# A change to a kernel

A Trainium2 kernel in Tile. Each change is traced through the code before it is run; then its result is given, and at the end why.

## The inputs

The reference program's inputs, by name, type and shape:

~~~text
L0_attn_hidden_states: float32 [16, 512, 256]
L0_attn_W_in: float32 [256, 1024]
L0_attn_conv_w: float32 [4, 512]
L0_attn_conv_b: float32 [512]
L0_attn_W_x: float32 [512, 48]
L0_attn_W_dt: float32 [16, 512]
L0_attn_b_dt: float32 [512]
L0_attn_A_log: float32 [512, 16]
L0_attn_D: float32 [512]
L0_attn_W_out: float32 [512, 256]
L0_ffn_w_gate: float32 [704, 256]
L0_ffn_w_up: float32 [704, 256]
L0_ffn_w_down: float32 [256, 704]
L1_attn_Wq: float32 [256, 256]
L1_attn_bq: float32 [256]
L1_attn_Wk: float32 [256, 256]
L1_attn_bk: float32 [256]
L1_attn_Wv: float32 [256, 256]
L1_attn_bv: float32 [256]
L1_attn_Wo: float32 [256, 256]
L1_attn_bo: float32 [256]
L1_ffn_base_w: float32 [256, 256]
L1_ffn_base_b: float32 [256]
L1_ffn_lora_A: float32 [256, 8]
L1_ffn_lora_B: float32 [8, 8, 256]
L1_ffn_router_w: float32 [8, 256]
L1_ffn_router_b: float32 [8]
~~~

## The kernel

This version passes the check below. Parts that the changes do not touch are left out, as marked.

~~~python
from contextlib import ExitStack
import concourse.bass as bass
import concourse.tile as tile
from concourse import mybir
from concourse._compat import with_exitstack
from concourse.masks import make_identity
F32 = mybir.dt.float32
BF16 = mybir.dt.bfloat16
AF = mybir.ActivationFunctionType
ALU = mybir.AluOpType
AX = mybir.AxisListType
PSUM = bass.MemoryType.PSUM
P = 128
NB, SEQ, D = 16, 512, 256
NC4 = SEQ // P
KD = D // P
DFF = 704
KF = 6
BLK = 16
DI = 512
NDC = DI // P
NS = 16
DTR = 16
DCONV = 4
NH, HD = 16, 16
NE, NR = 8, 8
NX = NE * NR + 1
EPS = 1e-5
MASKED = -1e30
@with_exitstack
def macaron_kernel(
    ctx: ExitStack,
    tc: tile.TileContext,
# ... lines 34 to 61 left out
):
    nc = tc.nc
    const = ctx.enter_context(tc.tile_pool(name="const", bufs=1))
    lnp = ctx.enter_context(tc.tile_pool(name="ln", bufs=2))
    ident = const.tile([P, P], F32, name="ident")
    make_identity(nc, ident)
    ones = const.tile([1, P], F32, name="ones")
    nc.gpsimd.memset(ones, 1.0)
    eps = const.tile([P, 1], F32, name="eps")
    nc.gpsimd.memset(eps, EPS)
    xs = []
    for b in range(NB):
        xb = const.tile([P, NC4, D], F32, name=f"x{b}", tag=f"x{b}")
        xs.append(xb)
    def load_x(b):
        nc.sync.dma_start(out=xs[b], in_=hidden[b].rearrange("(c p) d -> p c d", p=P))
    def store_x(b):
        nc.sync.dma_start(out=out[b].rearrange("(c p) d -> p c d", p=P), in_=xs[b])
    def layernorm(b):
        x = xs[b]
        st = lnp.tile([P, NC4, 6], F32, name="st", tag="st")
        mv = lnp.tile([P, NC4, 2], F32, name="mv", tag="mv")
        for c in range(NC4):
            nc.vector.bn_stats(out=st[:, c, :], in_=x[:, c, :])
            nc.vector.bn_aggr(out=mv[:, c, :], in_=st[:, c, :])
        sd = lnp.tile([P, NC4], F32, name="sd", tag="sd")
        nc.scalar.activation(sd, mv[:, :, 1], AF.Sqrt, bias=eps)
        rs = lnp.tile([P, NC4], F32, name="rs", tag="rs")
        nc.vector.reciprocal(rs, sd)
        xh = lnp.tile([P, NC4, D], F32, name="xh", tag="xh")
        for c in range(NC4):
            nc.vector.tensor_scalar(
                xh[:, c, :], x[:, c, :], mv[:, c, 0:1], rs[:, c : c + 1],
                op0=ALU.subtract, op1=ALU.mult,
            )
        return xh
    def transpose_seq(xh, dst, psum_pool, tag):
        for k in range(KD):
            pt = psum_pool.tile([P, SEQ], F32, name="pt", tag=tag)
            for c in range(NC4):
                nc.tensor.transpose(
                    pt[:, c * P : (c + 1) * P], xh[:, c, k * P : (k + 1) * P], ident
                )
            nc.scalar.copy(dst[:, k, :], pt)
    def quantise(pool, src, dst, n):
# ... lines 107 to 109 left out
        sc = pool.tile([P, nb], F32, name="sc", tag="q_sc")
# ... lines 111 to 114 left out
        ri = pool.tile([P, nb], F32, name="ri", tag="q_ri")
        nc.vector.reciprocal(ri, sc)
        sg = pool.tile([P, n], F32, name="sg", tag="q_sg")
# ... lines 118 to 122 left out
        v = pool.tile([P, n], F32, name="v", tag="q_v")
# ... lines 124 to 128 left out
        hi = pool.tile([P, n], F32, name="hi", tag="q_hi")
        lo = pool.tile([P, n], F32, name="lo", tag="q_lo")
# ... lines 131 to 137 left out
        nc.gpsimd.tensor_tensor(dst, hi, sg, op=ALU.mult)
    def ffn_weights(wpool):
        wgT = wpool.tile([P, KD, DFF], F32, name="wgT")
        wuT = wpool.tile([P, KD, DFF], F32, name="wuT")
        wdT = wpool.tile([P, KF, D], F32, name="wdT")
        with tc.tile_pool(name="wq", bufs=1) as wq, tc.tile_pool(
            name="wq_ps", bufs=2, space=PSUM
        ) as wps:
            nfull = DFF // P
            rest = DFF - nfull * P
            for src, dst in ((w_gate, wgT), (w_up, wuT)):
                raw = wq.tile([P, KF, D], F32, name="raw", tag="raw", bufs=2)
                nc.vector.memset(raw[:, nfull, :], 0.0)
                nc.sync.dma_start(
                    out=raw[:, :nfull, :],
                    in_=src[: nfull * P, :].rearrange("(c p) k -> p c k", p=P),
                )
                nc.sync.dma_start(out=raw[:rest, nfull, :], in_=src[nfull * P :, :])
                q = wq.tile([P, KF, D], F32, name="q", tag="q", bufs=2)
                quantise(
                    wq, raw.rearrange("p c k -> p (c k)"),
                    q.rearrange("p c k -> p (c k)"), KF * D,
                )
                for k in range(KD):
                    for c0, c1 in ((0, 4), (4, KF)):
                        pt = wps.tile([P, 4, P], F32, name="pt", tag="pt")
                        for c in range(c0, c1):
                            nc.tensor.transpose(
                                pt[:, c - c0, :], q[:, c, k * P : (k + 1) * P], ident
                            )
                        w = min(c1 * P, DFF) - c0 * P
                        nc.scalar.copy(
                            dst[:, k, c0 * P : c0 * P + w],
                            pt.rearrange("p c f -> p (c f)")[:, :w],
                        )
            raw = wq.tile([P, KD, DFF], F32, name="rawd", tag="raw", bufs=2)
            nc.sync.dma_start(out=raw, in_=w_down.rearrange("(c p) k -> p c k", p=P))
            q = wq.tile([P, KD, DFF], F32, name="qd", tag="q", bufs=2)
            quantise(
                wq, raw.rearrange("p c k -> p (c k)"),
                q.rearrange("p c k -> p (c k)"), KD * DFF,
            )
            for f in range(KF):
                fw = min(P, DFF - f * P)
                pt = wps.tile([P, 4, P], F32, name="pt", tag="pt")
                for c in range(KD):
                    nc.tensor.transpose(
                        pt[:fw, c, :], q[:, c, f * P : f * P + fw], ident
                    )
                nc.scalar.copy(
                    wdT[:fw, f, :].rearrange("p (c m) -> p c m", c=KD), pt[:fw, :KD, :]
                )
        return wgT, wuT, wdT
    def ffn_phase(weights, first):
        wgT, wuT, wdT = weights
        HF = DFF // 2
        with tc.tile_pool(name="f", bufs=2) as fp, tc.tile_pool(
            name="f_ps", bufs=2, space=PSUM
        ) as ps:
            xTs, hqs = {}, {}
            def part_x(b):
                xh = layernorm(b)
                xq = fp.tile([P, NC4, D], F32, name="xq", tag="xq")
                quantise(
                    fp, xh.rearrange("p c d -> p (c d)"),
                    xq.rearrange("p c d -> p (c d)"), NC4 * D,
                )
                xT = fp.tile([P, KD, SEQ], F32, name="xT", tag="xT")
                transpose_seq(xq, xT, ps, "tr")
                xTs[b] = xT
            def part_h(b, pair):
                xT = xTs[b]
                h = fp.tile([P, 2, DFF], F32, name="h", tag="h")
                for j in range(2):
                    c = pair * 2 + j
                    for half in range(2):
                        cols = slice(half * HF, (half + 1) * HF)
                        g = ps.tile([P, HF], F32, name="g", tag="g")
                        u = ps.tile([P, HF], F32, name="u", tag="u")
# ... lines 217 to 222 left out
                        sl = fp.tile([P, HF], F32, name="sl", tag="sl", bufs=3)
                        nc.scalar.activation(sl, g, AF.Silu)
                        nc.vector.tensor_tensor(h[:, j, cols], sl, u, op=ALU.mult)
                hq = fp.tile([P, 2, DFF], F32, name="hq", tag="hq")
# ... lines 227 to 231 left out
            def part_o(b, pair):
                hq = hqs.pop((b, pair))
                for j in range(2):
                    c = pair * 2 + j
                    hT = fp.tile([P, KF, P], F32, name="hT", tag="hT")
                    for f0, f1 in ((0, 4), (4, KF)):
                        pt = ps.tile([P, 4, P], F32, name="pt", tag="tr")
                        for f in range(f0, f1):
                            fw = min(P, DFF - f * P)
                            nc.tensor.transpose(
                                pt[:fw, f - f0, :], hq[:, j, f * P : f * P + fw], ident
                            )
                        if f1 == KF:
                            nc.scalar.copy(hT[:, 4, :], pt[:, 0, :])
                            nc.scalar.copy(hT[:64, 5, :], pt[:64, 1, :])
                        else:
                            nc.scalar.copy(hT[:, f0:f1, :], pt)
                    o = ps.tile([P, D], F32, name="o", tag="o")
                    for f in range(KF):
                        fw = min(P, DFF - f * P)
                        nc.tensor.matmul(
                            o, lhsT=hT[:fw, f, :], rhs=wdT[:fw, f, :],
                            start=(f == 0), stop=(f == KF - 1),
                        )
                    xc = xs[b][:, c, :]
                    nc.vector.scalar_tensor_tensor(
                        xc, o, 0.5, xc, op0=ALU.mult, op1=ALU.add
                    )
# ... lines 260 to 276 left out
    def mamba_phase():
        with tc.tile_pool(name="mw", bufs=1) as mw, tc.tile_pool(
            name="m1", bufs=1
        ) as m1, tc.tile_pool(name="m2", bufs=2) as m2, tc.tile_pool(
            name="m_y", bufs=1, space=PSUM
        ) as ps_y, tc.tile_pool(name="m_bc", bufs=1, space=PSUM) as ps_bc, tc.tile_pool(
            name="m_ps", bufs=2, space=PSUM
        ) as ps:
            w_in = mw.tile([P, KD, 2 * DI], F32, name="w_in")
            nc.sync.dma_start(out=w_in, in_=W_in.rearrange("(k p) f -> p k f", p=P))
            PW = 80
            w_x = mw.tile([P, NDC, PW], F32, name="w_x")
# ... lines 289 to 295 left out
            w_dt = mw.tile([DTR, DI], F32, name="w_dt")
            nc.sync.dma_start(out=w_dt, in_=W_dt)
            w_out = mw.tile([P, NDC, D], F32, name="w_out")
            nc.sync.dma_start(out=w_out, in_=W_out.rearrange("(c p) f -> p c f", p=P))
            cw = mw.tile([P, NDC, DCONV], F32, name="cw")
            nc.sync.dma_start(out=cw, in_=conv_wT.rearrange("(c p) k -> p c k", p=P))
            a_neg = mw.tile([P, NDC, NS], F32, name="a_neg")
# ... lines 303 to 306 left out
            for name, src in (("cb", conv_b), ("bdt", b_dt), ("dsk", D_skip)):
                t = mw.tile([P, NDC], F32, name=name)
# ... lines 309 to 311 left out
            def in_proj(xT, f):
                p = ps.tile([P, SEQ], F32, name="p", tag="mm")
                for k in range(KD):
                    nc.tensor.matmul(
                        p, lhsT=w_in[:, k, f * P : (f + 1) * P], rhs=xT[:, k, :],
                        start=(k == 0), stop=(k == KD - 1),
                    )
                return p
            def prepare(b):
                xh = layernorm(b)
                yield
                xT = m1.tile([P, KD, SEQ], F32, name="xT", tag="xT")
                transpose_seq(xh, xT, ps, "mm")
                yield
                u = m2.tile([P, NDC, SEQ], F32, name="u", tag="u")
                for c in range(NDC):
                    xp = m1.tile([P, SEQ + DCONV - 1], F32, name="xp", tag="xp", bufs=2)
# ... lines 329 to 344 left out
                pp = ps.tile([PW, SEQ], F32, name="pp", tag="mm")
# ... lines 346 to 350 left out
                proj = m2.tile([PW, SEQ], F32, name="proj", tag="proj")
                nc.scalar.copy(proj, pp)
                yield
                dt = m2.tile([P, NDC, SEQ], F32, name="dt", tag="dt")
                dtu = m2.tile([P, NDC, SEQ], F32, name="dtu", tag="dtu")
                for c in range(NDC):
                    p = ps.tile([P, SEQ], F32, name="p", tag="mm")
# ... lines 358 to 369 left out
                for c in range(NDC):
                    e = dtu[:, c, :]
                    lg = m2.tile([P, SEQ], F32, name="lg", tag="da", bufs=4)
                    nc.scalar.activation(lg, e, AF.Ln, bias=1.0)
                    w1 = m1.tile([P, SEQ], F32, name="w1", tag="w1", bufs=2)
# ... lines 375 to 387 left out
            def gate(b):
                zs = m1.tile([P, NDC, SEQ], F32, name="zs", tag="zs")
                for c in range(NDC):
                    p = in_proj(state[b][0], NDC + c)
                    nc.scalar.activation(zs[:, c, :], p, AF.Silu)
                return zs
            def finish(b, zs, y):
# ... lines 395 to 403 left out
                for t in range(NC4):
                    o = ps.tile([P, SEQ], F32, name="o", tag="mm")
# ... lines 406 to 412 left out
            def row_to_all(proj, row, n, tag):
                p = ps_bc.tile([P, SEQ], F32, name=tag, tag=tag)
                nc.tensor.matmul(
                    p, lhsT=ident[row : row + NS, row + n : row + n + 1].to_broadcast([NS, P]),
                    rhs=proj[row : row + NS, :], start=True, stop=True,
                )
                return p
            for _ in prepare(0):
                pass
            for b in range(NB):
# ... lines 423 to 425 left out
                y = ps_y.tile([P, NDC, SEQ], F32, name="y", tag="y")
                for n in range(NS):
                    bp = row_to_all(proj, 32, n, "bp")
                    cp = row_to_all(proj, 64, n, "cp")
                    bs = m2.tile([P, SEQ], F32, name="bs", tag="bs")
                    nc.scalar.copy(bs, bp)
                    for half in range(2):
                        cs = slice(2 * half, 2 * half + 2)
                        bx = m2.tile([P, 2, SEQ], F32, name="bx", tag="bx")
# ... lines 435 to 438 left out
                        h = m2.tile([P, 2, SEQ], F32, name="h", tag="h")
                        for j in range(2):
                            c = 2 * half + j
                            da = m2.tile([P, SEQ], F32, name="da", tag="da", bufs=4)
# ... lines 443 to 460 left out
    def lora_weights(wpool):
        wb = wpool.tile([P, KD, D], F32, name="lw_base")
        nc.sync.dma_start(out=wb, in_=base_wT.rearrange("(k p) f -> p k f", p=P))
        wr = wpool.tile([P, KD, NE + NR], F32, name="lw_small")
        nc.sync.dma_start(
            out=wr[:, :, :NE], in_=router_wT.rearrange("(k p) f -> p k f", p=P)
        )
        nc.sync.dma_start(
            out=wr[:, :, NE:], in_=lora_A.rearrange("(k p) f -> p k f", p=P)
        )
        lb = wpool.tile([NX, D], F32, name="lw_B")
        nc.sync.dma_start(out=lb[: NE * NR, :], in_=lora_B.rearrange("e r d -> (e r) d"))
        nc.vector.tensor_scalar(
            lb[: NE * NR, :], lb[: NE * NR, :], 2.0, None, op0=ALU.mult
        )
        nc.sync.dma_start(out=lb[NE * NR :, :], in_=base_b.unsqueeze(0))
        br = wpool.tile([1, NE + NR], F32, name="lw_br")
        nc.vector.memset(br, 0.0)
        nc.sync.dma_start(out=br[:, :NE], in_=router_b.unsqueeze(0))
        return wb, wr, lb, br
    def lora_phase(weights, last):
        wb, wr, lb, br = weights
        with tc.tile_pool(name="l", bufs=2) as lp, tc.tile_pool(
            name="l_ps", bufs=2, space=PSUM
        ) as ps:
            def part_g(b):
                xh = layernorm(b)
                xT = lp.tile([P, KD, SEQ], F32, name="xT", tag="xT")
                transpose_seq(xh, xT, ps, "tr")
                sm = ps.tile([P, NC4, NE + NR], F32, name="sm", tag="sm")
                for c in range(NC4):
                    for k in range(KD):
                        nc.tensor.matmul(
                            sm[:, c, :], lhsT=xT[:, k, c * P : (c + 1) * P],
                            rhs=wr[:, k, :], start=(k == 0), stop=False,
                        )
                    nc.tensor.matmul(sm[:, c, :], lhsT=ones, rhs=br, start=False, stop=True)
                s = lp.tile([P, NC4, NE + NR], F32, name="s", tag="s")
                nc.vector.tensor_copy(s, sm)
                lg, mid = s[:, :, :NE], s[:, :, NE:]
                mx = lp.tile([P, NC4], F32, name="mx", tag="mx")
                nc.vector.tensor_reduce(mx, lg, axis=AX.X, op=ALU.max)
                ex = lp.tile([P, NC4, NE], F32, name="ex", tag="ex")
                nc.vector.tensor_tensor(
                    ex, lg, mx.unsqueeze(2).to_broadcast([P, NC4, NE]), op=ALU.subtract
                )
                nc.scalar.activation(ex, ex, AF.Exp)
                nc.vector.tensor_reduce(mx, ex, axis=AX.X, op=ALU.add)
                nc.vector.reciprocal(mx, mx)
                gt = lp.tile([P, NC4, NE], BF16, name="gt", tag="gt")
                nc.vector.tensor_tensor(
                    gt, ex, mx.unsqueeze(2).to_broadcast([P, NC4, NE]), op=ALU.mult
                )
                cb = lp.tile([P, NC4, NX], F32, name="cb", tag="cb")
                nc.gpsimd.memset(cb[:, :, NE * NR :], 1.0)
                for c in range(NC4):
                    nc.vector.tensor_tensor(
                        cb[:, c, : NE * NR].rearrange("p (e r) -> p e r", e=NE),
                        gt[:, c, :].unsqueeze(2).to_broadcast([P, NE, NR]),
                        mid[:, c, :].unsqueeze(1).to_broadcast([P, NE, NR]), op=ALU.mult,
                    )
                return xT, cb
            def part_o(b, xT, cb):
                pt = ps.tile([NX, SEQ], F32, name="pt", tag="ct")
                for c in range(NC4):
                    nc.tensor.transpose(
                        pt[:, c * P : (c + 1) * P], cb[:, c, :], ident
                    )
                cT = lp.tile([NX, SEQ], F32, name="cT", tag="cT")
                nc.scalar.copy(cT, pt)
                for c in range(NC4):
                    o = ps.tile([P, D], F32, name="o", tag="o")
                    tok = slice(c * P, (c + 1) * P)
                    for k in range(KD):
                        nc.tensor.matmul(
                            o, lhsT=xT[:, k, tok], rhs=wb[:, k, :], start=(k == 0), stop=False
                        )
                    nc.tensor.matmul(o, lhsT=cT[:, tok], rhs=lb, start=False, stop=True)
                    xc = xs[b][:, c, :]
                    nc.vector.scalar_tensor_tensor(
                        xc, o, 0.5, xc, op0=ALU.mult, op1=ALU.add
                    )
                if last:
                    store_x(b)
            made = part_g(0)
            for b in range(NB):
                cur = made
                if b + 1 < NB:
                    made = part_g(b + 1)
                part_o(b, *cur)
    def attn_phase():
        with tc.tile_pool(name="aw", bufs=1) as aw, tc.tile_pool(
            name="a", bufs=2
        ) as ap, tc.tile_pool(name="a_ps", bufs=2, space=PSUM) as ps:
            wqk, bqk = [], []
            for name, w, bias in (("q", Wq, bq), ("k", Wk, bk)):
                t = aw.tile([P, KD, NH, 32], F32, name=f"w{name}")
                nc.vector.memset(t, 0.0)
                for k in range(KD):
                    nc.sync.dma_start(
                        out=t[:, k, :, :HD],
                        in_=w[k * P : (k + 1) * P, :].rearrange("p (h e) -> p h e", e=HD),
                    )
                bt = aw.tile([P, NH // 4], F32, name=f"b{name}")
                nc.vector.memset(bt, 0.0)
                src = bias.rearrange("(j i e) -> i e j", i=4, e=HD)
                for i in range(4):
                    nc.sync.dma_start(out=bt[32 * i : 32 * i + HD, :], in_=src[i])
                wqk.append(t.rearrange("p k h e -> p k (h e)"))
                bqk.append(bt)
            nc.vector.tensor_scalar(bqk[0], bqk[0], 0.25, None, op0=ALU.mult)
            wvo = []
            for name, w in (("v", Wv), ("o", Wo)):
                t = aw.tile([P, KD, D], F32, name=f"w{name}")
                nc.sync.dma_start(out=t, in_=w.rearrange("(k p) f -> p k f", p=P))
                wvo.append(t)
            brow = aw.tile([1, 2, D], F32, name="brow")
            nc.sync.dma_start(out=brow[:, 0, :], in_=bv.unsqueeze(0))
            nc.sync.dma_start(out=brow[:, 1, :], in_=bo.unsqueeze(0))
            rel = aw.tile([P, SEQ], F32, name="rel")
            nc.gpsimd.iota(
                rel, pattern=[[1, SEQ]], base=P - SEQ, channel_multiplier=-1,
                allow_small_or_imprecise_dtypes=True,
            )
            band = aw.tile([P, NH, SEQ], F32, name="band")
            for h in range(NH):
                slope = 2.0 ** (-8.0 / NH * (h + 1))
                nc.vector.tensor_scalar(band[:, h, :], rel, slope, None, op0=ALU.mult)
                nc.gpsimd.affine_select(
                    out=band[:, h, :], in_=band[:, h, :], compare_op=ALU.is_ge,
                    fill=MASKED, base=SEQ - P, pattern=[[-1, SEQ]], channel_multiplier=1,
                )
            def project(b):
                xh = layernorm(b)
                xT = ap.tile([P, KD, SEQ], F32, name="xT", tag="xT")
                transpose_seq(xh, xT, ps, "mm")
                yield
                qk = []
                for i, scale in ((0, 0.25), (1, 1.0)):
                    t = ap.tile([P, NH // 4, SEQ], F32, name="qk", tag=f"qk{i}")
                    for j in range(NH // 4):
                        p = ps.tile([P, SEQ], F32, name="p", tag="mm")
                        for k in range(KD):
                            nc.tensor.matmul(
                                p, lhsT=wqk[i][:, k, j * P : (j + 1) * P], rhs=xT[:, k, :],
                                start=(k == 0), stop=(k == KD - 1),
                            )
                        nc.scalar.activation(
                            t[:, j, :], p, AF.Identity, bias=bqk[i][:, j : j + 1], scale=scale
                        )
                        yield
                    qk.append(t)
                v = ap.tile([P, NC4, D], F32, name="v", tag="v")
                for c in range(NC4):
                    p = ps.tile([P, SEQ], F32, name="p", tag="mm")
                    for k in range(KD):
                        nc.tensor.matmul(
                            p[:, :D], lhsT=xT[:, k, c * P : (c + 1) * P], rhs=wvo[0][:, k, :],
                            start=(k == 0), stop=False,
                        )
                    nc.tensor.matmul(
                        p[:, :D], lhsT=ones, rhs=brow[:, 0, :], start=False, stop=True
                    )
                    nc.scalar.copy(v[:, c, :], p[:, :D])
                    yield
                made[b] = (qk[0], qk[1], v)
            made = {}
            def score(b, t, h):
                q, k, _ = made[b]
                ln = (t + 1) * P
                r0 = 32 * (h % 4)
                s = ps.tile([P, SEQ], F32, name="s", tag="s")
                nc.tensor.matmul(
                    s[:, :ln], lhsT=q[r0 : r0 + HD, h // 4, t * P : (t + 1) * P],
                    rhs=k[r0 : r0 + HD, h // 4, :ln], start=True, stop=True,
                )
                neg = ap.tile([P, SEQ], F32, name="neg", tag="neg", bufs=3)
                nm = ap.tile([P, 1], F32, name="nm", tag="nm", bufs=4)
                nc.vector.tensor_tensor_reduce(
                    out=neg[:, :ln], in0=s[:, :ln], in1=band[:, h, SEQ - ln :],
                    scale=-1.0, scalar=-MASKED, op0=ALU.add, op1=ALU.min, accum_out=nm,
                )
                return neg, nm
            def weigh(t, h, neg, nm, sums):
                ln = (t + 1) * P
                e = ap.tile([P, SEQ], F32, name="e", tag="e", bufs=3)
                nc.scalar.activation(
                    e[:, :ln], neg[:, :ln], AF.Exp, bias=nm, scale=-1.0,
                    accum_out=sums[:, h : h + 1],
                )
                pt = ps.tile([P, SEQ], F32, name="pt", tag="pt")
                for c in range(t + 1):
                    nc.tensor.transpose(
                        pt[:, c * P : (c + 1) * P], e[:, c * P : (c + 1) * P], ident
                    )
                eT = ap.tile([P, SEQ], F32, name="eT", tag="eT", bufs=3)
                if h % 2:
                    nc.scalar.copy(eT[:, :ln], pt[:, :ln])
                else:
                    nc.vector.tensor_copy(eT[:, :ln], pt[:, :ln])
                return eT
            def apply(b, t, h, eT, o):
                v = made[b][2]
                cols = slice(h * HD, (h + 1) * HD)
                for c in range(t + 1):
                    nc.tensor.matmul(
                        o[:, cols], lhsT=eT[:, c * P : (c + 1) * P], rhs=v[:, c, cols],
                        start=(c == 0), stop=(c == t),
                    )
            def close(b, t, sums, o):
                ri = ap.tile([P, NH], F32, name="ri", tag="ri")
                nc.vector.reciprocal(ri, sums)
                os = ap.tile([P, NH, HD], F32, name="os", tag="os")
                nc.vector.tensor_tensor(
                    os, o.rearrange("p (h e) -> p h e", e=HD),
                    ri.unsqueeze(2).to_broadcast([P, NH, HD]), op=ALU.mult,
                )
                of = os.rearrange("p h e -> p (h e)")
                p = ps.tile([P, SEQ], F32, name="p", tag="mm")
                for k in range(KD):
                    nc.tensor.transpose(
                        p[:, k * P : (k + 1) * P], of[:, k * P : (k + 1) * P], ident
                    )
                oT = ap.tile([P, D], F32, name="oT", tag="oT")
                nc.scalar.copy(oT, p[:, :D])
                r = ps.tile([P, SEQ], F32, name="r", tag="mm")
                for k in range(KD):
                    nc.tensor.matmul(
                        r[:, :D], lhsT=oT[:, k * P : (k + 1) * P], rhs=wvo[1][:, k, :],
                        start=(k == 0), stop=False,
                    )
                nc.tensor.matmul(r[:, :D], lhsT=ones, rhs=brow[:, 1, :], start=False, stop=True)
                xc = xs[b][:, t, :]
                nc.vector.tensor_tensor(xc, xc, r[:, :D], op=ALU.add)
            for _ in project(0):
                pass
            scored, weighed, closing = [], [], []
            def step_apply():
                b, t, h, eT, sums, o = weighed.pop(0)
                apply(b, t, h, eT, o)
                if h == NH - 1:
                    close(b, t, sums, o)
            def step_weigh():
                b, t, h, neg, nm, sums, o = scored.pop(0)
                weighed.append((b, t, h, weigh(t, h, neg, nm, sums), sums, o))
            for b in range(NB):
                ahead = project(b + 1) if b + 1 < NB else iter(())
                for t in range(NC4):
                    sums = ap.tile([P, NH], F32, name="sums", tag="sums", bufs=3)
                    o = ps.tile([P, D], F32, name="o", tag="o")
                    for h in range(NH):
                        scored.append((b, t, h, *score(b, t, h), sums, o))
                        if len(scored) > 1:
                            step_weigh()
                        if len(weighed) > 1:
                            step_apply()
                        if h % 4 == 1:
                            next(ahead, None)
                while scored:
                    step_weigh()
                while weighed:
                    step_apply()
                for _ in ahead:
                    pass
                del made[b]
    with tc.tile_pool(name="fw", bufs=1) as fw:
        weights = ffn_weights(fw)
        ffn_phase(weights, True)
        mamba_phase()
        ffn_phase(weights, False)
    lw = ctx.enter_context(tc.tile_pool(name="lw", bufs=1))
    weights = lora_weights(lw)
    lora_phase(weights, False)
    attn_phase()
    lora_phase(weights, True)
_INS = [
    "L0_attn_hidden_states",
# ... lines 738 to 764 left out
_TRANSPOSED = {"L0_attn_conv_w", "L1_ffn_base_w", "L1_ffn_router_w"}
_OUTS = [((NB, SEQ, D), "float32")]
def kernel(**inputs):
    import numpy as _np
    import concourse.bacc as _bacc
    import concourse.tile as _tile
    from concourse import mybir as _mybir
    from concourse.bass_utils import run_bass_kernel_spmd as _run
    nc = _bacc.Bacc("TRN2", target_bir_lowering=False, num_devices=1)
    arrays, args = {}, []
    for name in _INS:
        a = _np.asarray(inputs[name])
        a = _np.ascontiguousarray(a.T if name in _TRANSPOSED else a)
        arrays[f"in_{name}_dram"] = a
        args.append(
            nc.dram_tensor(
                f"in_{name}_dram", a.shape, _mybir.dt.from_np(a.dtype), kind="ExternalInput"
            ).ap()
        )
    for i, (shape, dtype) in enumerate(_OUTS):
        dt = _mybir.dt.from_np(_np.dtype(dtype))
        args.append(nc.dram_tensor(f"out_{i}_dram", shape, dt, kind="ExternalOutput").ap())
    with _tile.TileContext(nc) as tc:
        macaron_kernel(tc, *args)
    r = _run(nc, [arrays], core_ids=[0])
    got = tuple(r.results[0][f"out_{i}_dram"] for i in range(len(_OUTS)))
    return got[0]
~~~

## The check

Each version is built for the chip and then run in the instruction-level simulator with its race detector on. The run must end, and the outputs must be finite and agree with the reference within bounds. A version can fail by a data race, a semaphore race, a deadlock, NaN or inf, wrong values, a read of memory that it has not written, or a refusal by the build. The simulator fills memory that was never written with NaN and refuses most reads of bytes that still belong to an earlier tile. Tile gives a tile its slot at its first write; tiles of one tag take their slots in the order in which the code first writes them, while other ready work may be reordered; a deadlock over slots is found when the kernel is built.

## Change 1, to the kernel above

~~~diff
--- before.py
+++ after.py
@@ -549,11 +549,19 @@
                     made = part_g(b + 1)
                 part_o(b, *cur)
     def attn_phase():
+        RS, RM = HD, HD + 1
+        NJ = NH // 4
+        HV = HD + 1
+        VW = NH * HV + 16
+        EOFF = (0, 512, 896, 1152)
+        EW = 1280
         with tc.tile_pool(name="aw", bufs=1) as aw, tc.tile_pool(
             name="a", bufs=2
-        ) as ap, tc.tile_pool(name="a_ps", bufs=2, space=PSUM) as ps:
-            wqk, bqk = [], []
-            for name, w, bias in (("q", Wq, bq), ("k", Wk, bk)):
+        ) as ap, tc.tile_pool(name="a_s", bufs=3, space=PSUM) as ps_s, tc.tile_pool(
+            name="a_ps", bufs=2, space=PSUM
+        ) as ps:
+            wqk = []
+            for name, w in (("q", Wq), ("k", Wk)):
                 t = aw.tile([P, KD, NH, 32], F32, name=f"w{name}")
                 nc.vector.memset(t, 0.0)
                 for k in range(KD):
@@ -561,168 +569,297 @@
                         out=t[:, k, :, :HD],
                         in_=w[k * P : (k + 1) * P, :].rearrange("p (h e) -> p h e", e=HD),
                     )
-                bt = aw.tile([P, NH // 4], F32, name=f"b{name}")
-                nc.vector.memset(bt, 0.0)
-                src = bias.rearrange("(j i e) -> i e j", i=4, e=HD)
-                for i in range(4):
-                    nc.sync.dma_start(out=bt[32 * i : 32 * i + HD, :], in_=src[i])
                 wqk.append(t.rearrange("p k h e -> p k (h e)"))
-                bqk.append(bt)
-            nc.vector.tensor_scalar(bqk[0], bqk[0], 0.25, None, op0=ALU.mult)
             wvo = []
             for name, w in (("v", Wv), ("o", Wo)):
                 t = aw.tile([P, KD, D], F32, name=f"w{name}")
                 nc.sync.dma_start(out=t, in_=w.rearrange("(k p) f -> p k f", p=P))
                 wvo.append(t)
-            brow = aw.tile([1, 2, D], F32, name="brow")
-            nc.sync.dma_start(out=brow[:, 0, :], in_=bv.unsqueeze(0))
-            nc.sync.dma_start(out=brow[:, 1, :], in_=bo.unsqueeze(0))
-            rel = aw.tile([P, SEQ], F32, name="rel")
+            bvb = aw.tile([P, D], F32, name="bvb")
+            nc.sync.dma_start(out=bvb, in_=bv.unsqueeze(0).to_broadcast([P, D]))
+            bob = aw.tile([P, D], F32, name="bob")
+            nc.sync.dma_start(out=bob, in_=bo.unsqueeze(0).to_broadcast([P, D]))
+            bq_t = aw.tile([P, NJ], F32, name="bq_t")
+            nc.vector.memset(bq_t, 0.0)
+            bk_t = aw.tile([P, NJ], F32, name="bk_t")
+            nc.vector.memset(bk_t, 0.0)
+            for bt, bias in ((bq_t, bq), (bk_t, bk)):
+                src = bias.rearrange("(j i e) -> i e j", i=4, e=HD)
+                for i in range(4):
+                    nc.sync.dma_start(out=bt[32 * i : 32 * i + HD, :], in_=src[i])
+            nc.vector.tensor_scalar(bq_t, bq_t, 0.25, None, op0=ALU.mult)
+            prow = aw.tile([P, 1], F32, name="prow")
             nc.gpsimd.iota(
-                rel, pattern=[[1, SEQ]], base=P - SEQ, channel_multiplier=-1,
+                prow, pattern=[[0, 1]], base=0, channel_multiplier=1,
                 allow_small_or_imprecise_dtypes=True,
             )
-            band = aw.tile([P, NH, SEQ], F32, name="band")
+            for i in range(1, 4):
+                rows = prow[32 * i : 32 * i + 32, :]
+                nc.vector.tensor_scalar(rows, rows, -32.0 * i, None, op0=ALU.add)
+            is_s = aw.tile([P, 1], F32, name="is_s")
+            nc.vector.tensor_scalar(is_s, prow, float(RS), None, op0=ALU.is_equal)
+            neg_m = aw.tile([P, 1], F32, name="neg_m")
+            nc.vector.tensor_scalar(
+                neg_m, prow, float(RM), -1.0, op0=ALU.is_equal, op1=ALU.mult
+            )
+            nc.vector.tensor_scalar(bq_t, bq_t, is_s, None, op0=ALU.add)
+            slope = aw.tile([P, NJ], F32, name="slope")
             for h in range(NH):
-                slope = 2.0 ** (-8.0 / NH * (h + 1))
-                nc.vector.tensor_scalar(band[:, h, :], rel, slope, None, op0=ALU.mult)
-                nc.gpsimd.affine_select(
-                    out=band[:, h, :], in_=band[:, h, :], compare_op=ALU.is_ge,
-                    fill=MASKED, base=SEQ - P, pattern=[[-1, SEQ]], channel_multiplier=1,
-                )
+                i, j = h % 4, h // 4
+                nc.vector.memset(
+                    slope[32 * i : 32 * i + 32, j : j + 1], 2.0 ** (-8.0 / NH * (h + 1))
+                )
+            nc.vector.tensor_scalar(slope, slope, is_s, None, op0=ALU.mult)
+            nc.vector.tensor_scalar(bk_t, bk_t, neg_m, None, op0=ALU.add)
+            pos = aw.tile([P, SEQ], F32, name="pos")
+            nc.gpsimd.iota(
+                pos, pattern=[[1, SEQ]], base=0, channel_multiplier=0,
+                allow_small_or_imprecise_dtypes=True,
+            )
+            kadd = aw.tile([P, NJ, SEQ], F32, name="kadd")
+            for j in range(NJ):
+                nc.vector.tensor_scalar(
+                    kadd[:, j, :], pos, slope[:, j : j + 1], bk_t[:, j : j + 1],
+                    op0=ALU.mult, op1=ALU.add,
+                )
+            id16 = aw.tile([P, P], BF16, name="id16")
+            nc.vector.tensor_copy(id16, ident)
+            mask = aw.tile([P, P], BF16, name="mask")
+            nc.vector.memset(mask, 0.0)
+            nc.gpsimd.affine_select(
+                out=mask, in_=mask, compare_op=ALU.is_ge, fill=MASKED, base=0,
+                pattern=[[-1, P]], channel_multiplier=1,
+            )
+            mask_k = aw.tile([P, P], BF16, name="mask_k")
+            nc.vector.memset(mask_k, 0.0)
+            nc.gpsimd.affine_select(
+                out=mask_k, in_=mask_k, compare_op=ALU.is_ge, fill=MASKED, base=0,
+                pattern=[[1, P]], channel_multiplier=-1,
+            )
+            mxs, vas = [], []
+            for r in range(3):
+                if r < 2:
+                    mx = aw.tile([P, NC4, 4, 32], F32, name=f"mx{r}")
+                    nc.gpsimd.memset(mx, 0.0)
+                    mxs.append(mx)
+                va = aw.tile([P, NC4, VW], F32, name=f"va{r}")
+                nc.gpsimd.memset(va, 1.0)
+                vas.append(va)
+            qs, ks = {}, {}
             def project(b):
                 xh = layernorm(b)
+                nc.gpsimd.tensor_tensor(
+                    xs[b], xs[b], bob.unsqueeze(1).to_broadcast([P, NC4, D]), op=ALU.add
+                )
                 xT = ap.tile([P, KD, SEQ], F32, name="xT", tag="xT")
                 transpose_seq(xh, xT, ps, "mm")
                 yield
-                qk = []
-                for i, scale in ((0, 0.25), (1, 1.0)):
-                    t = ap.tile([P, NH // 4, SEQ], F32, name="qk", tag=f"qk{i}")
-                    for j in range(NH // 4):
-                        p = ps.tile([P, SEQ], F32, name="p", tag="mm")
+                for half in range(2):
+                    p = ps.tile([P, 2, D], F32, name="p", tag="mm")
+                    for c in range(2):
+                        t = 2 * half + c
                         for k in range(KD):
                             nc.tensor.matmul(
-                                p, lhsT=wqk[i][:, k, j * P : (j + 1) * P], rhs=xT[:, k, :],
-                                start=(k == 0), stop=(k == KD - 1),
+                                p[:, c, :], lhsT=xT[:, k, t * P : (t + 1) * P],
+                                rhs=wvo[0][:, k, :], start=(k == 0), stop=(k == KD - 1),
                             )
-                        nc.scalar.activation(
-                            t[:, j, :], p, AF.Identity, bias=bqk[i][:, j : j + 1], scale=scale
-                        )
-                        yield
-                    qk.append(t)
-                v = ap.tile([P, NC4, D], F32, name="v", tag="v")
-                for c in range(NC4):
+                    dst = vas[b % 3][:, 2 * half : 2 * half + 2, : NH * HV]
+                    nc.vector.tensor_tensor(
+                        dst.rearrange("p c (h e) -> p c h e", e=HV)[:, :, :, :HD],
+                        p.rearrange("p c (h e) -> p c h e", e=HD),
+                        bvb.rearrange("p (h e) -> p h e", e=HD).unsqueeze(1).to_broadcast(
+                            [P, 2, NH, HD]
+                        ),
+                        op=ALU.add,
+                    )
+                    yield
+                for j in range(NJ):
+                    cols = slice(j * P, (j + 1) * P)
                     p = ps.tile([P, SEQ], F32, name="p", tag="mm")
                     for k in range(KD):
                         nc.tensor.matmul(
-                            p[:, :D], lhsT=xT[:, k, c * P : (c + 1) * P], rhs=wvo[0][:, k, :],
-                            start=(k == 0), stop=False,
-                        )
-                    nc.tensor.matmul(
-                        p[:, :D], lhsT=ones, rhs=brow[:, 0, :], start=False, stop=True
-                    )
-                    nc.scalar.copy(v[:, c, :], p[:, :D])
+                            p, lhsT=wqk[0][:, k, cols], rhs=xT[:, k, :],
+                            start=(k == 0), stop=(k == KD - 1),
+                        )
+                    q = ap.tile([P, SEQ], F32, name="q", tag="q", bufs=6)
+                    nc.scalar.activation(
+                        q, p, AF.Identity, bias=bq_t[:, j : j + 1], scale=0.25
+                    )
+                    qs[b, j] = q
                     yield
-                made[b] = (qk[0], qk[1], v)
-            made = {}
-            def score(b, t, h):
-                q, k, _ = made[b]
-                ln = (t + 1) * P
-                r0 = 32 * (h % 4)
-                s = ps.tile([P, SEQ], F32, name="s", tag="s")
-                nc.tensor.matmul(
-                    s[:, :ln], lhsT=q[r0 : r0 + HD, h // 4, t * P : (t + 1) * P],
-                    rhs=k[r0 : r0 + HD, h // 4, :ln], start=True, stop=True,
-                )
-                neg = ap.tile([P, SEQ], F32, name="neg", tag="neg", bufs=3)
-                nm = ap.tile([P, 1], F32, name="nm", tag="nm", bufs=4)
-                nc.vector.tensor_tensor_reduce(
-                    out=neg[:, :ln], in0=s[:, :ln], in1=band[:, h, SEQ - ln :],
-                    scale=-1.0, scalar=-MASKED, op0=ALU.add, op1=ALU.min, accum_out=nm,
-                )
-                return neg, nm
-            def weigh(t, h, neg, nm, sums):
-                ln = (t + 1) * P
-                e = ap.tile([P, SEQ], F32, name="e", tag="e", bufs=3)
+                    p = ps.tile([P, SEQ], F32, name="p", tag="mm")
+                    for k in range(KD):
+                        nc.tensor.matmul(
+                            p, lhsT=wqk[1][:, k, cols], rhs=xT[:, k, :],
+                            start=(k == 0), stop=(k == KD - 1),
+                        )
+                    kk = ap.tile([P, SEQ], F32, name="kk", tag="kk", bufs=6)
+                    nc.vector.tensor_tensor(kk, p, kadd[:, j, :], op=ALU.add)
+                    ks[b, j] = kk
+                    yield
+            def peak_step(b, j, part, pair):
+                q, k = qs[b, j], ks[b, j]
+                mx = mxs[(b * NJ + j) % 2]
+                s = ps_s.tile([P, 2, SEQ], F32, name="s", tag="s")
+                tiles = (((0, 0), (1, P)), ((2, 0),), ((3, 0),))[part]
+                for n, (t, off) in enumerate(tiles):
+                    ln = (t + 1) * P
+                    for i in range(2):
+                        r0 = 32 * (2 * pair + i)
+                        nc.tensor.matmul(
+                            s[:, i, off : off + ln],
+                            lhsT=q[r0 : r0 + HD + 1, t * P : (t + 1) * P],
+                            rhs=k[r0 : r0 + HD + 1, :ln],
+                            start=(n == 0), stop=False, skip_group_check=True,
+                        )
+                for i in range(2):
+                    for t, off in tiles:
+                        nc.tensor.matmul(
+                            s[:, i, off + t * P : off + (t + 1) * P], lhsT=id16, rhs=mask,
+                            start=False, stop=True, skip_group_check=True,
+                        )
+                for t, off in tiles:
+                    nc.vector.tensor_reduce(
+                        mx[:, t, 2 * pair : 2 * pair + 2, RM],
+                        s[:, :, off : off + (t + 1) * P], axis=AX.X, op=ALU.max,
+                    )
+            def peak_rows(b, j):
+                mx = mxs[(b * NJ + j) % 2]
+                p = ps.tile([P, SEQ], F32, name="p", tag="mm")
+                for t in range(NC4):
+                    nc.tensor.transpose(
+                        p[:, t * P : (t + 1) * P],
+                        mx[:, t, :, :].rearrange("p i e -> p (i e)"), ident,
+                    )
+                q = qs[b, j]
+                nc.vector.tensor_tensor(q, q, p, op=ALU.add)
+            def weigh_step(b, j, part, pair, eT):
+                q, k = qs[b, j], ks[b, j]
+                s = ps_s.tile([P, 2, SEQ], F32, name="s", tag="s")
+                chunks = ((0,), (1,), (2, 3))[part]
+                e0 = EOFF[chunks[0]]
+                for n, c in enumerate(chunks):
+                    off = EOFF[c] - e0
+                    w = SEQ - c * P
+                    for i in range(2):
+                        r0 = 32 * (2 * pair + i)
+                        nc.tensor.matmul(
+                            s[:, i, off : off + w],
+                            lhsT=k[r0 : r0 + HD + 2, c * P : (c + 1) * P],
+                            rhs=q[r0 : r0 + HD + 2, c * P :],
+                            start=(n == 0), stop=False, skip_group_check=True,
+                        )
+                for i in range(2):
+                    for c in chunks:
+                        off = EOFF[c] - e0
+                        nc.tensor.matmul(
+                            s[:, i, off : off + P], lhsT=id16, rhs=mask_k,
+                            start=False, stop=True, skip_group_check=True,
+                        )
+                w = 512 if part == 0 else 384
                 nc.scalar.activation(
-                    e[:, :ln], neg[:, :ln], AF.Exp, bias=nm, scale=-1.0,
-                    accum_out=sums[:, h : h + 1],
-                )
-                pt = ps.tile([P, SEQ], F32, name="pt", tag="pt")
-                for c in range(t + 1):
+                    eT[:, 2 * pair : 2 * pair + 2, e0 : e0 + w], s[:, :, :w], AF.Exp
+                )
+            def apply_part(b, j, eT, o, chunks):
+                va = vas[b % 3]
+                for c in chunks:
+                    for i in range(4):
+                        h = 4 * j + i
+                        nc.tensor.matmul(
+                            o[32 * i : 32 * i + 32, c * P :],
+                            lhsT=va[:, c, h * HV : h * HV + 32],
+                            rhs=eT[:, i, EOFF[c] : EOFF[c] + SEQ - c * P],
+                            start=(c == 0), stop=(c == NC4 - 1),
+                        )
+            def divide(j, o, os):
+                oT = ap.tile([P, SEQ], F32, name="oT", tag="oT")
+                nc.scalar.copy(oT, o)
+                yield
+                p = ps.tile([P, NC4, 4, 32], F32, name="p", tag="mm")
+                for t in range(NC4):
                     nc.tensor.transpose(
-                        pt[:, c * P : (c + 1) * P], e[:, c * P : (c + 1) * P], ident
-                    )
-                eT = ap.tile([P, SEQ], F32, name="eT", tag="eT", bufs=3)
-                if h % 2:
-                    nc.scalar.copy(eT[:, :ln], pt[:, :ln])
-                else:
-                    nc.vector.tensor_copy(eT[:, :ln], pt[:, :ln])
-                return eT
-            def apply(b, t, h, eT, o):
-                v = made[b][2]
-                cols = slice(h * HD, (h + 1) * HD)
-                for c in range(t + 1):
-                    nc.tensor.matmul(
-                        o[:, cols], lhsT=eT[:, c * P : (c + 1) * P], rhs=v[:, c, cols],
-                        start=(c == 0), stop=(c == t),
-                    )
-            def close(b, t, sums, o):
-                ri = ap.tile([P, NH], F32, name="ri", tag="ri")
-                nc.vector.reciprocal(ri, sums)
-                os = ap.tile([P, NH, HD], F32, name="os", tag="os")
+                        p[:, t, :, :].rearrange("p i e -> p (i e)"),
+                        oT[:, t * P : (t + 1) * P], ident,
+                    )
+                ri = ap.tile([P, NC4, 4], F32, name="ri", tag="ri")
+                nc.vector.reciprocal(ri, p[:, :, :, HD])
                 nc.vector.tensor_tensor(
-                    os, o.rearrange("p (h e) -> p h e", e=HD),
-                    ri.unsqueeze(2).to_broadcast([P, NH, HD]), op=ALU.mult,
-                )
-                of = os.rearrange("p h e -> p (h e)")
-                p = ps.tile([P, SEQ], F32, name="p", tag="mm")
+                    os[:, :, 64 * j : 64 * j + 64].rearrange("p t (i e) -> p t i e", e=HD),
+                    p[:, :, :, :HD],
+                    ri.unsqueeze(3).to_broadcast([P, NC4, 4, HD]), op=ALU.mult,
+                )
+                yield
+            def close(b, os):
+                oT = ap.tile([P, KD, SEQ], F32, name="oTk", tag="oTk", bufs=1)
                 for k in range(KD):
-                    nc.tensor.transpose(
-                        p[:, k * P : (k + 1) * P], of[:, k * P : (k + 1) * P], ident
-                    )
-                oT = ap.tile([P, D], F32, name="oT", tag="oT")
-                nc.scalar.copy(oT, p[:, :D])
-                r = ps.tile([P, SEQ], F32, name="r", tag="mm")
-                for k in range(KD):
-                    nc.tensor.matmul(
-                        r[:, :D], lhsT=oT[:, k * P : (k + 1) * P], rhs=wvo[1][:, k, :],
-                        start=(k == 0), stop=False,
-                    )
-                nc.tensor.matmul(r[:, :D], lhsT=ones, rhs=brow[:, 1, :], start=False, stop=True)
-                xc = xs[b][:, t, :]
-                nc.vector.tensor_tensor(xc, xc, r[:, :D], op=ALU.add)
+                    p = ps.tile([P, SEQ], F32, name="p", tag="mm")
+                    for t in range(NC4):
+                        nc.tensor.transpose(
+                            p[:, t * P : (t + 1) * P], os[:, t, k * P : (k + 1) * P], ident
+                        )
+                    nc.scalar.copy(oT[:, k, :], p)
+                    yield
+                for half in range(2):
+                    r = ps.tile([P, 2, D], F32, name="r", tag="mm")
+                    for c in range(2):
+                        t = 2 * half + c
+                        for k in range(KD):
+                            nc.tensor.matmul(
+                                r[:, c, :], lhsT=oT[:, k, t * P : (t + 1) * P],
+                                rhs=wvo[1][:, k, :], start=(k == 0), stop=(k == KD - 1),
+                            )
+                    xc = xs[b][:, 2 * half : 2 * half + 2, :]
+                    nc.vector.tensor_tensor(xc, xc, r, op=ALU.add)
+                    yield
+            units = [(b, j) for b in range(NB) for j in range(NJ)]
             for _ in project(0):
                 pass
-            scored, weighed, closing = [], [], []
-            def step_apply():
-                b, t, h, eT, sums, o = weighed.pop(0)
-                apply(b, t, h, eT, o)
-                if h == NH - 1:
-                    close(b, t, sums, o)
-            def step_weigh():
-                b, t, h, neg, nm, sums, o = scored.pop(0)
-                weighed.append((b, t, h, weigh(t, h, neg, nm, sums), sums, o))
-            for b in range(NB):
-                ahead = project(b + 1) if b + 1 < NB else iter(())
-                for t in range(NC4):
-                    sums = ap.tile([P, NH], F32, name="sums", tag="sums", bufs=3)
-                    o = ps.tile([P, D], F32, name="o", tag="o")
-                    for h in range(NH):
-                        scored.append((b, t, h, *score(b, t, h), sums, o))
-                        if len(scored) > 1:
-                            step_weigh()
-                        if len(weighed) > 1:
-                            step_apply()
-                        if h % 4 == 1:
-                            next(ahead, None)
-                while scored:
-                    step_weigh()
-                while weighed:
-                    step_apply()
-                for _ in ahead:
-                    pass
-                del made[b]
+            ahead = iter(())
+            eTs, oss, side = {}, {}, []
+            def aside(n):
+                for _ in range(n):
+                    while side:
+                        if next(side[0], side) is side:
+                            side.pop(0)
+                            continue
+                        break
+                    else:
+                        next(ahead, None)
+            for u in range(len(units) + 2):
+                A = units[u] if u < len(units) else None
+                C = units[u - 1] if 0 <= u - 1 < len(units) else None
+                Dn = units[u - 2] if u >= 2 else None
+                if A and A[1] == 0:
+                    for _ in ahead:
+                        pass
+                    ahead = project(A[0] + 1) if A[0] + 1 < NB else iter(())
+                steps = [(part, pair) for part in range(3) for pair in range(2)]
+                if C:
+                    eTs[C] = ap.tile([P, 4, EW], F32, name="eT", tag="eT")
+                if Dn:
+                    if Dn[1] == 0:
+                        oss[Dn[0]] = ap.tile([P, NC4, D], F32, name="os", tag="os")
+                    o = ps.tile([P, SEQ], F32, name="o", tag="mm")
+                    apply_part(*Dn, eTs[Dn], o, (0, 1))
+                for n, (part, pair) in enumerate(steps):
+                    if A:
+                        peak_step(*A, part, pair)
+                    if n == 0:
+                        if C:
+                            peak_rows(*C)
+                        if Dn:
+                            apply_part(*Dn, eTs[Dn], o, (2, 3))
+                            side.append(divide(Dn[1], o, oss[Dn[0]]))
+                            aside(1)
+                            del eTs[Dn]
+                            if Dn[1] == NJ - 1:
+                                side.append(close(Dn[0], oss.pop(Dn[0])))
+                    if C:
+                        weigh_step(*C, part, pair, eTs[C])
+                    if n:
+                        aside(1)
+            while side:
+                aside(1)
     with tc.tile_pool(name="fw", bufs=1) as fw:
         weights = ffn_weights(fw)
         ffn_phase(weights, True)
~~~

### Trace

1. Hunks in order.
   - New constants RS=16, RM=17, NJ=4, HV=17, VW=288, EOFF, EW=1280.
   - PSUM pools: `a_s` (3 bufs, tag "s") and `a_ps` (2 bufs, tag "mm" only).
   - Setup: `bvb`, `bob`, `bq_t`, `bk_t`, `prow`, `is_s`, `neg_m`, `slope`, `pos`, `kadd`, `id16`, `mask`, `mask_k`, two `mx`, three `va`. `band`, `rel` and `brow` go.
   - `project` writes `va[b % 3]` and per-unit `q`, `kk` (6 bufs each), and adds `bob` to `xs[b]`.
   - New `peak_step`, `peak_rows`, `weigh_step`, `apply_part`, `divide`, `close`, and a three-stage unit loop with side generators.

2. PSUM space. `s` is [P,2,512] F32, 4096 bytes, two banks; three give six. Tag "mm" is 2048 bytes, two give two. The sum is eight of eight banks, and the first lora pool is already closed.

3. SBUF, in bytes per partition, small tiles padded to 32.
   - const: 16·4096 + 512 + 512 + 32 = 66592.
   - ln: 2·(96+32+32+32+4096) = 8576.
   - lw: 2048+128+1024+64 = 3264.
   - aw: wq, wk 8192; wv, wo 4096; bvb, bob 2048; six small tiles 192; pos 2048; kadd 8192; id16 and masks 768; mx 4096; va 3·4608 = 13824. Sum 43456.
   - ap: xT 8192; q 12288; kk 12288; eT 2·20480 = 40960; oT 4096; ri 128; os 8192; oTk 4096. Sum 90240.
   - Total 212128. The Trainium skill's SBUF page leaves about 208 KiB, 212992 bytes. It fits by about 700 bytes, which is tight.

4. Setup values. `prow` is p, then each 32-row group has 32·i subtracted, giving p mod 32. `is_s` is 1 on row 16, `neg_m` is -1 on row 17. `bq_t` is zeroed, filled by DMA, scaled by 0.25, then gets `is_s`. Weight columns 16..31 of each head are zero, so `q` row 16 is 1 and row 17 is 0. `kadd` row 16 is slope·pos and row 17 is -1. The dot product over 17 rows is therefore q·k + slope·kpos. It differs from the old slope·(k−q) by a per-query constant, which softmax removes.

5. Masks. `mask` keeps p − col ≥ 0 (query row, key column). `mask_k` keeps col − p ≥ 0 (key row, query column). With `lhsT=id16` the product is the mask itself; 0·(-1e30) is zero, so no NaN arises. Both operands are bf16 and the accumulator is fp32.

6. Does one `start` lose another region of the same bank in `peak_step`? Part 0 writes `s[:, i, 0:128]` with start, then `s[:, i, 128:384]` without. The first clears the bank's bits; the second finds its columns clear and overwrites. The mask matmul then adds on columns 0:128 and 256:384, whose bits are set. Heads i=0 and i=1 sit in separate banks. The PSUM page allows exactly this, `first_mm` only on the first matmul in the bank with disjoint columns.

7. Row tiles: r0 = 32·(2·pair+i), and bank i sees only one of them per `s` tile. The mask matmul has K=128 and writes the same bank afterwards. The stated collision is between different row tiles of one tiling mode; a full-array matmul covers every row group. The skill does not describe a small row tile followed by a full-array matmul, so this is a remaining risk rather than a found fault.

8. `weigh_step`: part 0, c=0, w=512; part 1, c=1, w=384; part 2, c=2 at 0:256 and c=3 at 256:384. The Exp reads 512, 384, 384 columns, all written. Ends in eT are 512, 896, 1280 = EW. Row 17 contributes (-1)·max, so exponents are at most about 0.

9. `peak_rows` transposes `mx[:, t]` into rows 32·i+e. Only column RM was reduced into; the rest is memset to 0. Adding it to `q` alters row 17 alone. The unit parity `(b * NJ + j) % 2` matches writer and reader one trip apart.

10. `apply_part`: lhsT columns h·17 to h·17+32, last 255+32 = 287 ≤ 288, all memset or written. Output row 16 of each quadrant is the sum, and rows 17..31 are finite leftovers. Column tiles occupy partitions 0/32/64/96 of one bank, distinct quadrants. c=0 starts all 512 columns per quadrant; later c add on `c * P:`. `stop` comes only at c=3 on columns 384:512. Whether a group check cares is not shown; on the hardware `last_mm` has no effect.

11. `divide`: p[token, t, i, e] over `p[:, :, :, HD]`, placed at 64·j+16·i+e in `os`, matching head 4j+i. `bob` enters `xs[b]` after the layernorm reads it, by dependency tracking. GpSimd touches only SBUF there. The widest operand has three free dimensions, within the 3-D tensor_tensor layout.

12. Can the `q` ring deadlock? project gives 11 yields. At u=0 five go to `ahead`: transpose, v, v, q4, k4. At u=1: q5, k5, q6 (after n=3), k6, q7. q6 is index 6 of a six-slot ring and needs unit 0 released, but unit 0's `weigh_step` n=4, 5 stand later in the code. Meanwhile q6 and k6 each hold an "mm" slot. Those weigh steps use only "s", `eT` and existing q/k, so they are ready work and may pass; then both slots free.

13. q7 then holds one "mm" slot until unit 1 is released at u=2. Unit 1 needs `peak_rows`, which needs "mm". The next "mm" tile in code order is `o` of unit 0. It takes the other slot, and both of its `apply_part` calls need only eT of unit 0. The copy to `oT` in `aside(1)` frees it. `peak_rows(1)` takes that slot and frees it, then `divide` does the same. k7 takes it and waits for unit 1's weigh steps, which need no "mm". No later "mm" tile stands before those steps, because project ends. The cycle does not close.

14. Middle trips: at u=4b two of six asides go to `divide`, four to `ahead` (transpose, v, v, q0). At u=4b+1, `divide` and `close` take all six. At 4b+2: k0, q1, k1, q2, needing unit 4b, finished at 4b+1. At 4b+3: k2, q3, k3, needing unit 4b+1, finished at 4b+2. `eT` with two bufs: unit u−1 written while u−2 is read, u−3 done. `va[(b+1) % 3]` was last read for b−2 at u=4b−3.

15. Last trips: at u=65 A and C are None; `o` is applied and `close` is appended. `while side: aside(1)` drains it. The s ring keeps code order, and no weigh step depends on a later peak.

16. Weighing: no certain fault was found. The riskiest new access is the "mm"/`q` wait at u=1 and 2, closed by the early `nc.scalar.copy(oT, o)` and by weigh steps needing no "mm". Next come the SBUF margin of about 700 bytes, and the open points on group checks and tiling modes. The forecast is a pass.

Verdict before the run: it passes the check (chance of passing: 77 in 100).

### Result

The version passed the check. It also gave the right result on a Trainium2 chip.

## Why change 1 passed

A near version produced NaN or inf:

~~~text
NonfiniteError: dt.float32@s_20978_set:[[1024, 128], [1, 1024]]_acted has 10 nonfinite elements, 0.00762939453125%
~~~

From that version to this one (the hunks that bear on the fault; 2 others are left out):

~~~diff
--- before.py
+++ after.py
@@ -629,9 +631,16 @@
                 pattern=[[-1, P]], channel_multiplier=1,
             )
+            mask_k = aw.tile([P, P], BF16, name="mask_k")
+            nc.vector.memset(mask_k, 0.0)
+            nc.gpsimd.affine_select(
+                out=mask_k, in_=mask_k, compare_op=ALU.is_ge, fill=MASKED, base=0,
+                pattern=[[1, P]], channel_multiplier=-1,
+            )
             mxs, vas = [], []
-            for r in range(2):
-                mx = aw.tile([P, NC4, 4, 32], F32, name=f"mx{r}")
-                nc.gpsimd.memset(mx, 0.0)
-                mxs.append(mx)
+            for r in range(3):
+                if r < 2:
+                    mx = aw.tile([P, NC4, 4, 32], F32, name=f"mx{r}")
+                    nc.gpsimd.memset(mx, 0.0)
+                    mxs.append(mx)
                 va = aw.tile([P, NC4, VW], F32, name=f"va{r}")
                 nc.gpsimd.memset(va, 1.0)
@@ -739,5 +748,12 @@
                             lhsT=k[r0 : r0 + HD + 2, c * P : (c + 1) * P],
                             rhs=q[r0 : r0 + HD + 2, c * P :],
-                            start=(n == 0), stop=True, skip_group_check=True,
+                            start=(n == 0), stop=False, skip_group_check=True,
+                        )
+                for i in range(2):
+                    for c in chunks:
+                        off = EOFF[c] - e0
+                        nc.tensor.matmul(
+                            s[:, i, off : off + P], lhsT=id16, rhs=mask_k,
+                            start=False, stop=True, skip_group_check=True,
                         )
                 w = 512 if part == 0 else 384
@@ -745,13 +761,6 @@
                     eT[:, 2 * pair : 2 * pair + 2, e0 : e0 + w], s[:, :, :w], AF.Exp
                 )
-                if pair == 1:
-                    for c in chunks:
-                        blk = eT[:, :, EOFF[c] : EOFF[c] + P]
-                        nc.gpsimd.affine_select(
-                            out=blk, in_=blk, compare_op=ALU.is_ge, fill=0.0, base=0,
-                            pattern=[[0, 4], [1, P]], channel_multiplier=-1,
-                        )
             def apply_part(b, j, eT, o, chunks):
-                va = vas[b % 2]
+                va = vas[b % 3]
                 for c in chunks:
                     for i in range(4):
~~~

The place that could most easily have broken is the Exp in `weigh_step`. There `s` has keys on partitions and queries on columns. Row `RM` subtracts a peak that `peak_step` took under the causal `mask`, so it bounds only keys at or before the query. The later keys of a diagonal block can score far higher: head 0 has slope 2^-0.5 = 0.707, and key 127 against query 0 adds 0.707 · 127 = 89.8. The fp32 exponential overflows near 88.7.

The line that keeps it right is the added matmul `lhsT=id16, rhs=mask_k`. It accumulates -1e30 onto those elements in PSUM before `AF.Exp`, so they become 0.

The near version had no such matmul. It ran Exp first and cleared the blocks afterwards with `nc.gpsimd.affine_select(... fill=0.0 ...)`. Its message names an activation over `s` with 128 rows of 1024 contiguous values, which fits part 0, where `w` is 512 for two heads. Ten elements of 131072 are 0.0076 percent. That they are above-diagonal head 0 entries is likely, not printed. The deciding rule comes from the code and the message: the check rejects a nonfinite activation result even when a later instruction would overwrite it.

The trace in hindsight. Step 5 decided it in part: it gave the sense of `mask_k` and excluded NaN, without asking why the mask must precede Exp. Step 8 is false in its reason: "Row 17 contributes (-1)·max, so exponents are at most about 0". Row 17 alone leaves about 89.8, before the q·k difference, above the diagonal; `mask_k` supplies the bound. Step 16 therefore named other risks and missed this one. The byte total 212128, the eight banks and the 11 yields recount correctly. The pass settles the doubts of steps 3, 10, 12 and 13: space, group checks and slot waits. The chip run gave the right result with step 7's mix of row tile and full-array matmul.

To carry over. When a change transposes masked scores before an exponential, check that the subtracted peak bounds every element the Exp reads, including those cleared later; if it was taken under a mask and the masked scores can lie more than about 88.7 above it, apply the same mask, or another bound, before the Exp.
